# A change to a kernel

A Trainium2 kernel in raw Bass. Each change is traced through the code before it is run; then its result is given, and at the end why.

## The inputs

From the reference program:

~~~python
kernel_name = 'mk_decoder_preln_d2_seqx_r8_1da5e3'
~~~

The reference program's inputs, by name, type and shape:

~~~text
x: float32 [32, 64, 256]
ctx_2048: float32 [32, 64, 256]
L0_attn_wq_codes: float32 [256, 2048]
L0_attn_wq_scales: float32 [8, 2048]
L0_attn_bq: float32 [2048]
L0_attn_wk_codes: float32 [256, 2048]
L0_attn_wk_scales: float32 [8, 2048]
L0_attn_bk: float32 [2048]
L0_attn_wv_codes: float32 [256, 2048]
L0_attn_wv_scales: float32 [8, 2048]
L0_attn_bv: float32 [2048]
L0_attn_wo_codes: float32 [2048, 256]
L0_attn_wo_scales: float32 [64, 256]
L0_attn_bo: float32 [256]
L0_xattn_wq: float32 [256, 2048]
L0_xattn_wk: float32 [256, 512]
L0_xattn_wv: float32 [256, 512]
L0_xattn_wo: float32 [2048, 256]
L0_xattn_wk_ctx: float32 [256, 512]
L0_xattn_wv_ctx: float32 [256, 512]
L0_xattn_q_norm_w: float32 [128]
L0_xattn_k_norm_w: float32 [128]
L0_ffn_w_gate: float32 [256, 1024]
L0_ffn_w_up: float32 [256, 1024]
L0_ffn_w_down: float32 [1024, 256]
L1_attn_Wq: float32 [256, 256]
L1_attn_Wk: float32 [256, 64]
L1_attn_Wv: float32 [256, 64]
L1_attn_Wo: float32 [256, 256]
L1_ffn_gate_weight: float32 [32, 256]
L1_ffn_gate_up_proj: float32 [32, 192, 256]
L1_ffn_down_proj: float32 [32, 256, 96]
L1_ffn_similarity: float32 [32, 32]
~~~

## The kernel

This version passes the check below. Parts that the changes do not touch are left out, as marked.

~~~python
import numpy as np
from contextlib import ExitStack, contextmanager
import concourse.bass as bass
from concourse import mybir
F32 = mybir.dt.float32
F16 = mybir.dt.float16
I32 = mybir.dt.int32
BF16 = mybir.dt.bfloat16
ALU = mybir.AluOpType
ACT = mybir.ActivationFunctionType
AX = mybir.AxisListType
P = 128
B, S, D = 32, 64, 256
TOKENS = B * S
KD = D // P
TILES = TOKENS // P
SUBS = 4
STEPS = TILES // SUBS
TOK = SUBS * P
LN_EPS = 1e-5
class Tally:
    def __init__(self, core, name, per):
        self.sem = core.sem(name)
        self.per = per
    def at(self, i, k):
        return i * self.per + (self.per + k)
    def before(self, i, k):
        return i * self.per + k
# ... lines 29 to 55 left out
        self.ps = ctx.enter_context(nc.psum_tensor("ps", [P, 8, 512], F32))
# ... lines 57 to 59 left out
        self.ident = base.take([P, P], F32)
# ... lines 61 to 69 left out
    def sem(self, name):
        handle = self.nc.alloc_semaphore(name)
        self.sems.append(handle)
        return handle
# ... lines 74 to 81 left out
    step = min(CHUNK, src.shape[1])
    return [(src[:, c:c + step], *(p[:, c:c + step] for p in parts)) for c in range(0, src.shape[1], step)]
def stage_weights(core, sp, jobs, first):
    for j, (src, hi, lo) in enumerate(jobs, first):
# ... lines 86 to 90 left out
    for j, (src, hi, lo) in enumerate(jobs, first):
# ... lines 92 to 101 left out
    def step(instruction):
        nonlocal k
        instruction.then_inc(tally.sem, 1)
        k += 1
        dve.wait_ge(tally.sem, tally.at(i, k))
# ... lines 107 to 111 left out
        step(nc.vector.scalar_tensor_tensor(out=t, in0=out, scalar=-0.5, in1=v, op0=ALU.mult, op1=ALU.mult))
        step(nc.vector.tensor_tensor(u, t, out, ALU.mult))
        step(nc.vector.scalar_tensor_tensor(out=out, in0=u, scalar=1.5, in1=out, op0=ALU.add, op1=ALU.mult))
# ... lines 115 to 123 left out
def normalise(core, dve, out, tile):
    return core.nc.vector.tensor_scalar(out, core.x[:, tile, :], core.meanvar[:, tile, 0:1], core.rstd[:, tile, :],
                                        ALU.subtract, ALU.mult)
def spread(ap, n):
    return ap.unsqueeze(len(ap.shape)).broadcast_to([*ap.shape, n])
def steps(engine, body):
    body(0, lambda k: k >= 0)
    with engine.Fori(1, STEPS) as i:
        body(i, lambda k: True)
    body(STEPS, lambda k: k < 0)
def credit(eng, *tallies):
    for t in tallies:
        eng.sem_inc(t.sem, t.per)
def product(nc, out, stationary, moving, start, stop, group=True):
    pairs = [(a, b) for x, a in enumerate(stationary) for y, b in enumerate(moving) if x + y < 2]
    for n, (a, b) in enumerate(pairs):
        last = nc.tensor.matmul(out, a, b, start=start and n == 0, stop=stop and n == len(pairs) - 1,
                                skip_group_check=not group)
    return last
ATTN_HEADS, ATTN_HD = 16, 128
# ... lines 144 to 146 left out
ATTN_RING = 4
ATTN_RAWS = 4
ATTN_SMALL = 6 * 16
ATTN_PER_GROUP = 3 * KD + 1
# ... lines 151 to 167 left out
def attn_stage(core, w, jobs=(), first=0):
    nc, ps = core.nc, core.ps
    Q, K, V, SC, T, O, A = 0, 1, 2, 3, 4, 5, (6, 7)
    region = Region(core, AT_ATTN)
    sb = lambda shape, dt=F32: region.take(shape, dt)
    bias, bo = sb([P, 3, ATTN_HEADS]), sb([P, D])
    x_all = [sb([P, STEPS, KD, TOK], F16) for p in range(2)]
    xT = [sb([P, KD, TOK], F16) for p in range(2)]
    xnorm = sb([P, ATTN_RING, D])
# ... lines 177 to 185 left out
    sem = lambda name: core.sem("attn_" + name)
# ... lines 187 to 190 left out
    s_normed, s_turned, s_hi, s_lo, s_biased = (sem(c) for c in ("normed", "x_turned", "x_hi", "x_lo", "biased"))
    tally = lambda name, per: Tally(core, "attn_" + name, per)
# ... lines 193 to 200 left out
    turned = tally("probs_turned", ATTN_HEADS)
# ... lines 202 to 206 left out
    added = tally("added", SUBS)
# ... lines 208 to 311 left out
            def body(i, alive):
                for t in range(ATTN_HEADS):
                    h = t - 1
                    if alive(h):
                        act.wait_ge(shifted.sem, shifted.at(i, h + 1))
                        act.wait_ge(probs.sem, probs.at(i, 2 * h - 2))
                        nc.scalar.activation(e[:, h % 2], shift[:, h % 2], ACT.Exp, scale=ATTN_SCALE).then_inc(exped.sem, 1)
                    h = t - 3
                    if alive(h):
                        act.wait_ge(turned.sem, turned.at(i, h + 1))
                        act.wait_ge(mixed.sem, mixed.at(i, h - 1))
                        nc.scalar.activation(pT[:, h % 2, :], ps[:, T, :], ACT.Copy).then_inc(pT_kept.sem, 1)
                    if alive(t):
                        h, g, s = t, t // ATTN_GROUP, t % ATTN_GROUP
                        act.wait_ge(q_ready.sem, q_ready.at(i, h + 1))
                        act.wait_ge(scored.sem, scored.at(i, h - 1))
                        nc.scalar.activation(qT[:, h % 2, :], ps[:, Q, :], ACT.Identity, bias=bias[:, 0, h:h + 1]).then_inc(q_kept.sem, 1)
                        act.wait_ge(v_ready.sem, v_ready.at(i, t + 1))
                        act.wait_ge(mixed.sem, mixed.at(i, (g - 1) * ATTN_GROUP))
                        nc.scalar.activation(v[:, g % 2, s, :], ps[:, V, :], ACT.Copy).then_inc(v_kept.sem, 1)
                    h = t - 3
                    if alive(h):
                        hh = h % ATTN_HEADS
                        act.wait_ge(mixed.sem, mixed.at(i, h + 1))
                        act.wait_ge(projected.sem, projected.at(i, h - 1))
                        nc.scalar.activation(oT[0][:, h % 2, :], ps[:, O, :], ACT.Identity, bias=bias[:, 2, hh:hh + 1]).then_inc(o_hi.sem, 1)
# ... lines 338 to 456 left out
CROSS_TURNS = 2 + CROSS_KVH
# ... lines 458 to 474 left out
def cross_stage(core, w, jobs=(), first=0):
    nc, ps = core.nc, core.ps
    QP, KVP, TQ, SC, PT, O, ACC, LNB = range(8)
    tally = lambda name, per: Tally(core, "x_" + name, per)
    xn = tally("xn", SUBS)
    xn_turned = tally("xn_turned", SUBS)
    x_hi = tally("x_hi", SUBS)
# ... lines 482 to 491 left out
    turned, turn_kept = tally("turned", SUBS * CROSS_TURNS), tally("turn_kept", SUBS * CROSS_TURNS)
# ... lines 493 to 499 left out
    added = tally("added", SUBS)
    s_ctx = [core.sem("x_ctx0"), core.sem("x_ctx1")]
    s_const, s_tables = core.sem("x_const"), core.sem("x_tables")
    L_TURN, L_PROJ, L_ROPE, L_FLIP, L_SCORE, L_PROB, L_PTURN, L_MIX, L_OUT = 1, 4, 8, 9, 11, 12, 13, 14, 15
    region = Region(core, AT_CROSS)
    with ExitStack() as own:
        def sb(name, shape, dt):
            return region.take(shape, dt)
        xT = [sb(f"xT{p}", [P, 2, KD, P], F16) for p in range(2)]
        cT = [sb(f"cT{p}", [P, 2, KD, P], F16) for p in range(2)]
        xnorm = sb("xnorm", [P, 2, D], F32)
# ... lines 511 to 529 left out
        ident = sb("ident", [P, P], BF16)
# ... lines 531 to 533 left out
        def unit(t, lag):
            k = t - lag
            return k, k // CROSS_KVH, k % CROSS_KVH
# ... lines 537 to 543 left out
        def _(pe):
            credit(pe, xn_turned, kv_ready, q_ready, turned, scored, p_turned, mixed, projected)
            def body(i, alive):
# ... lines 547 to 625 left out
        def _(act):
            credit(act, x_hi, kv_kept, q_kept, squared, turn_kept, exped, pT_kept, o_hi)
            def body(i, alive):
# ... lines 629 to 688 left out
        def _(dve):
# ... lines 690 to 702 left out
            def body(i, alive):
# ... lines 704 to 822 left out
FFN_MEMBERS = 4
# ... lines 824 to 828 left out
        self.gate = [region.take([P, KD, FFN_FF], F16) for p in range(2)]
        self.up = [region.take([P, KD, FFN_FF], F16) for p in range(2)]
        self.down = [region.take([P, FFN_FFT, D], F16) for p in range(2)]
# ... lines 832 to 839 left out
def ffn_stage(core, w, jobs=(), first=0):
    nc, ps = core.nc, core.ps
    G, U, ACC, R = (0, 1), (2, 3), (4, 5), 6
    region = Region(core, AT_FFN)
    sb = lambda shape, dt=F32: region.take(shape, dt)
    xnorm = sb([P, SUBS, D])
    xT = [sb([P, 2, KD, TOK], F16) for p in range(2)]
    silu = sb([P, 2, TOK])
# ... lines 848 to 852 left out
    hT = [sb([P, FFN_MEMBERS, TOK], F16) for p in range(2)]
    sem = lambda name: core.sem("ffn_" + name)
    s_settled, s_normed, s_turned, s_xhi, s_xlo = (sem(c) for c in ("stats", "normed", "turned", "xhi", "xlo"))
    s_gate, s_up, s_silu, s_h, s_mag = (sem(c) for c in ("gate", "up", "silu", "h", "mag"))
    s_beats, s_votes, s_kept, s_hi, s_lo, s_down, s_added = (sem(c) for c in ("beats", "votes", "kept", "hi", "lo", "down", "added"))
    BEATS, VOTES = 4, 7
    with nc.Block() as block:
# ... lines 860 to 884 left out
        def _(dve):
# ... lines 886 to 890 left out
            def gated(k):
                dve.wait_ge(s_silu, k + 1)
                dve.wait_ge(s_up, k + 1)
                if k >= 2 * FFN_MEMBERS:
                    dve.wait_ge(s_hi, k - 2 * FFN_MEMBERS + 1)
                    dve.wait_ge(s_lo, k - 2 * FFN_MEMBERS + 1)
                nc.vector.tensor_tensor(h[:, k // FFN_MEMBERS % 2, k % FFN_MEMBERS], ps[:, U[k % 2], :], silu[:, k % 2], ALU.mult).then_inc(s_h, 1)
# ... lines 898 to 919 left out
            def keep(g):
                dve.wait_ge(s_votes, VOTES * (g + 1))
                dve.wait_ge(s_mag, FFN_MEMBERS * (g + 1))
                for f, (least, op) in enumerate(((2.0, ALU.is_ge), (1.0, ALU.is_ge), (0.0, ALU.is_ge), (1.0, ALU.is_le))):
                    hv = h[:, g % 2, f]
                    nc.vector.scalar_tensor_tensor(out=hv, in0=votes[:, f], scalar=least, in1=hv, op0=op, op1=ALU.mult).then_inc(s_kept, 1)
            def add(j):
                dve.wait_ge(s_down, FFN_FFT * (j + 1))
                for s in range(SUBS):
                    tile = core.x[:, j * SUBS + s, :]
                    nc.vector.tensor_tensor(tile, ps[:, ACC[s // 2], s % 2 * D:(s % 2 + 1) * D], tile, ALU.add).then_inc(s_added, 1)
# ... lines 931 to 988 left out
        def _(act):
            def x_hi(j, c):
                act.wait_ge(s_turned, KD * j + c + 1)
                if j >= 2:
                    act.wait_ge(s_up, FFN_FFT * (j - 1))
                nc.scalar.activation(xT[0][:, j % 2, c], ps[:, R, :], ACT.Copy).then_inc(s_xhi, 1)
# ... lines 995 to 1018 left out
CH_SETS, CH_RGS, CH_HALF = 8, 4, 4
# ... lines 1020 to 1040 left out
def channel_stage(core, keys):
    nc, ps = core.nc, core.ps
    A, T, O = (0, 2), (4, 5, 6), 7
    kp = keys.rows
    region = Region(core, (AT_CHANNEL_K[1], AT_CHANNEL[1]))
    sb = lambda shape, dt=F32: region.take(shape, dt)
    qp = sb([P, CH_RING, CH_SETS, D], F16)
    xnorm = sb([P, D])
# ... lines 1049 to 1059 left out
    sem = lambda name: core.sem("ch_" + name)
    pair = lambda name: [sem(name + "0"), sem(name + "1")]
    q_in, k_in, v_in, m_in, o_out, o_in, t_in, i_out = (pair(c) for c in ("q_in", "k_in", "v_in", "m_in", "o_out", "o_in", "t_in", "i_out"))
    s_norm, s_hi, s_lo, s_vset, s_ones, s_zero = (sem(c) for c in ("norm", "hi", "lo", "vset", "ones", "zero"))
# ... lines 1064 to 1073 left out
    def bank(user):
        return A[user % 2]
    with nc.Block() as block:
# ... lines 1077 to 1143 left out
        def _(pe):
# ... lines 1145 to 1160 left out
            for n in range(2 * CH_SLOTS + CH_C_LAG):
# ... lines 1162 to 1172 left out
                if 0 <= b < CH_SLOTS:
# ... lines 1174 to 1176 left out
                    done = b * CH_RGS + 2 * b_pair + 2 - len(T)
# ... lines 1178 to 1324 left out
def alibi_stage(core, w, keys):
    nc, ps = core.nc, core.ps
    LNB, QB, KB_, VB, SC, PT, O, ACC = range(8)
    tally = lambda name, per: Tally(core, "al_" + name, per)
    normed, x_lo = tally("normed", SUBS), tally("x_lo", SUBS)
    xn_turned, x_hi = tally("xn_turned", SUBS), tally("x_hi", SUBS)
# ... lines 1331 to 1337 left out
    projected, added = tally("projected", SUBS), tally("added", SUBS)
    s_const, s_zero = core.sem("al_const"), core.sem("al_zero")
# ... lines 1340 to 1344 left out
    sb = lambda name, shape, dt: region.take(shape, dt)
    xT = [sb(f"xT{p}", [P, 2, KD, P], F16) for p in range(2)]
    xnorm = sb("xnorm", [P, 2, D], F32)
# ... lines 1348 to 1357 left out
    def unit(t, lag):
        k = t - lag
        return k, k // ALIBI_PAIRS, k % ALIBI_PAIRS
    with nc.Block() as block:
# ... lines 1362 to 1380 left out
        def _(pe):
            credit(pe, xn_turned, q_ready, k_ready, v_ready, scored, p_turned, mixed, projected)
            def body(i, alive):
# ... lines 1384 to 1445 left out
        def _(act):
            credit(act, x_hi, q_kept, k_kept, v_kept, exped, pT_kept, o_hi)
            act.wait_ge(s_zero, 2)
            def body(i, alive):
# ... lines 1450 to 1489 left out
        def _(dve):
# ... lines 1491 to 1496 left out
            def body(i, alive):
                for t in range(ALIBI_UNITS):
# ... lines 1499 to 1503 left out
                    if alive(k):
# ... lines 1505 to 1507 left out
                        nc.vector.scalar_tensor_tensor(out=lg.rearrange("p (r g) k -> p r (g k)", r=2), in0=ps[:, SC, :].rearrange("p (r n) -> p r n", r=2),
                                                       scalar=ALIBI_SCALE, in1=bias.rearrange("p g k -> p (g k)").unsqueeze(1).broadcast_to([P, 2, ALIBI_KVH * S]),
                                                       op0=ALU.mult, op1=ALU.add).then_inc(biased.sem, 1)
# ... lines 1511 to 1513 left out
                        nc.vector.tensor_tensor(lg, lg, spread(top[:, k % 2, :], S), ALU.subtract).then_inc(shifted.sem, 1)
                    k, s, a = unit(t, L_TURN)
                    if alive(k) and a == 0:
                        dve.wait_ge(x_hi.sem, x_hi.at(i, s + 1))
                        nc.vector.tensor_tensor(xT[1][:, s % 2], ps[:, LNB, 0:D].rearrange("p (c q) -> p c q", c=KD),
                                                xT[0][:, s % 2], ALU.subtract).then_inc(x_lo.sem, 1)
                    k, s, a = unit(t, L_PROB)
                    if alive(k):
                        dve.wait_ge(exped.sem, exped.at(i, k + 1))
                        dve.wait_ge(probs.sem, probs.at(i, k - 1))
                        nc.vector.tensor_reduce(total[:, k % 2, :], e[:, k % 2], AX.X, ALU.add).then_inc(totalled.sem, 1)
# ... lines 1525 to 1527 left out
                    if alive(k):
                        dve.wait_ge(o_hi.sem, o_hi.at(i, k + 1))
                        nc.vector.tensor_tensor(oT[1][:, s % 2, a, :], ps[:, O, 0:P], oT[0][:, s % 2, a, :], ALU.subtract).then_inc(o_lo.sem, 1)
                    k, s, a = unit(t, L_OUT)
                    if alive(k) and a == ALIBI_PAIRS - 1:
                        dve.wait_ge(projected.sem, projected.at(i, s + 1))
                        tile = core.x[:, i * SUBS + s, :]
                        nc.vector.tensor_tensor(tile, ps[:, ACC, 0:D], tile, ALU.add).then_inc(added.sem, 1)
                        dve.wait_ge(added.sem, added.at(i, s + 1))
# ... lines 1537 to 1539 left out
        def _(pool):
            credit(pool, probs)
            nc.gpsimd.memset(keys.rows, 1.0).then_inc(s_ones, 1)
            def split_context(n):
# ... lines 1544 to 1548 left out
                nc.gpsimd.tensor_tensor(clo[:, n % 2], craw[:, n % 2], chi[:, n % 2], ALU.subtract).then_inc(c_lo, 1)
            for i in range(STEPS + 1):
                alive = (lambda k: k >= 0) if i == 0 else (lambda k: k < 0) if i == STEPS else (lambda k: True)
                for t in range(ALIBI_UNITS):
                    k, s, a = unit(t, L_PROB)
                    if alive(k):
                        pool.wait_ge(inverse.sem, inverse.at(i, k + 1))
                        pool.wait_ge(p_turned.sem, p_turned.at(i, k - 1))
                        nc.gpsimd.tensor_tensor(prob[:, k % 2], e[:, k % 2], spread(inv[:, k % 2, :], S), ALU.mult).then_inc(probs.sem, 1)
                    if t % 2 and i < STEPS:
                        split_context(i * SUBS + t // 2)
# ... lines 1560 to 1567 stand in the diff
        self.down = [region.take([P, MOE_UNITS, D], F16) for p in range(2)]
    def jobs(self, core):
        out = []
        for k in range(KD):
            out += chunks(core.ins["L1_ffn_gate_up_proj"][k * P:(k + 1) * P, :], [q[:, k, :] for q in self.up])
# ... lines 1573 to 1602 stand in the diff
    s4 = sb([P, SUBS])
    best8 = sb([P, SUBS, MOE_TOPK])
    at8 = sb([P, SUBS, MOE_TOPK], I32)
    at8f = sb([P, SUBS * MOE_TOPK])
    iota = sb([P, MOE_EXPERTS])
    hot = sb([P, SUBS * MOE_TOPK, MOE_EXPERTS])
    picked = sb([P, SUBS * MOE_TOPK, MOE_EXPERTS])
    hotT = sb([P, SUBS, P])
    simdiag = sb([P, P])
    unit_diag = sb([P, P])
    cand = sb([P, SUBS * MOE_SECOND, MOE_PRIMARY])
    prod = sb([P, MOE_SECOND, MOE_PRIMARY * MOE_EXPERTS])
    take = sb([P, SUBS * MOE_SECOND, MOE_PRIMARY])
    best = sb([P, SUBS * MOE_SECOND])
    keep = sb([P, SUBS * MOE_SECOND])
    rest = sb([P, SUBS * MOE_SECOND])
# ... lines 1619 to 1632 stand in the diff
            sp.dma_start(router_raw, core.ins["L1_ffn_gate_weight"].rearrange("(k p) e -> p k e", p=P)).then_inc(s_const, 16)
            sp.dma_start(iota, core.ins["iota"]).then_inc(s_const, 16)
            sp.dma_start(select, core.ins["select"]).then_inc(s_const, 16)
            sp.wait_ge(s_setup, 1)
            for m in range(MOE_SECOND):
# ... lines 1638 to 1744 stand in the diff
                dve.wait_ge(s_setup, 2)
                nc.vector.tensor_tensor(router[1], router_raw, router[0], ALU.subtract).then_inc(s_setup, 1)
                nc.vector.tensor_scalar(unit_diag, core.ident, -1.0, 1.0, ALU.mult, ALU.add).then_inc(s_setup, 1)
                dve.wait_ge(s_setup, 4)
                nc.vector.tensor_tensor(simdiag, simdiag, unit_diag, ALU.mult).then_inc(s_setup, 1)
# ... lines 1750 to 1760 stand in the diff
                for s in range(SUBS):
                    dve.sem_inc(core.passed, 1)
# ... lines 1763 to 1783 stand in the diff
                step(nc.vector.tensor_tensor(take, cand, spread(best, MOE_PRIMARY), ALU.is_ge))
                for j in range(MOE_PRIMARY):
# ... lines 1786 to 1792 stand in the diff
                step(nc.vector.tensor_reduce(extra, take.rearrange("p (s m) j -> p s j m", s=SUBS), AX.X, ALU.add))
                step(nc.vector.tensor_tensor(coef[:, :, 0:MOE_PRIMARY], best8[:, :, 0:MOE_PRIMARY], extra, ALU.add))
# ... lines 1795 to 1874 stand in the diff
        attn = AttnWeights(Region(core, AT_ATTN_W))
        cross = CrossWeights(Region(core, AT_CROSS_W))
        ffn_region = Region(core, AT_FFN_W)
        ffn, alibi = FfnWeights(ffn_region), AlibiWeights(ffn_region)
        moe = MoeWeights(Region(core, AT_MOE_W))
        keys = ChannelKeys(core)
        later = [cross.jobs(core), ffn.jobs(core) + alibi.jobs(core), moe.jobs(core)]
        first = [sum(len(j) for j in later[:n]) for n in range(3)]
        with core.stage():
            attn_stage(core, attn, later[0], first[0])
        with core.stage():
            cross_stage(core, cross, later[1], first[1])
# ... lines 1887 to 1894 left out
def constants():
# ... lines 1896 to 1910 left out
    select = (row[:, None] % MOE_EXPERTS == column[None]) & (row[:, None] < 2 * MOE_EXPERTS)
# ... lines 1912 to 1953 left out
~~~

## The check

Each version is built for the chip and then run in the instruction-level simulator with its race detector on. The run must end, and the outputs must be finite and agree with the reference within bounds. A version can fail by a data race, a semaphore race, a deadlock, NaN or inf, wrong values, a read of memory that it has not written, or a refusal by the build. The simulator fills memory that was never written with NaN and refuses most reads of bytes that still belong to an earlier tile. The race detector takes semaphore waits and drains, with what follows from them, as order. Queue order serves between TensorE's matmuls and transposes, except in the row-tile case below; on another engine it does not order a compute instruction's write after an earlier compute instruction's read, whatever the distance. It also counts as data races, when nothing orders them, two engines on one PSUM bank and 32-partition quadrant, reads included; two matmuls from different row tiles of one tiling mode into one bank and quadrant; and two Pool instructions in which different Q7 cores both read or both write the same 16 partitions, the cores being counted from each operand's start partition. A wait on an engine's compute instruction covers its earlier compute instructions. Most reads of SBUF or PSUM bytes last written under another tensor's name are refused, padding included.

## Change 1, to the kernel above

~~~diff
--- before.py
+++ after.py
@@ -1560,8 +1560,11 @@
 MOE_EXPERTS, MOE_TOPK, MOE_PRIMARY, MOE_FF = 32, 8, 4, 96
 MOE_SECOND = MOE_TOPK - MOE_PRIMARY
 MOE_UNITS = MOE_EXPERTS * MOE_FF // P
+MOE_ALL = STEPS * MOE_UNITS
 MOE_THRESHOLD = 0.5
-MOE_FRONT = 16
+MOE_AHEAD = 14
+MOE_HELD = 18
+MOE_ROUTE_FIRST, MOE_ROUTE_AT = 11, 8
 class MoeWeights:
     def __init__(self, region):
         self.up = [region.take([P, KD, MOE_UNITS * 2 * P], F16) for p in range(2)]
@@ -1573,30 +1576,23 @@
         src = core.ins["L1_ffn_down_proj"].rearrange("f u d -> f (u d)")
         out += chunks(src, [q.rearrange("f u d -> f (u d)") for q in self.down])
         return out
+def moe_schedule():
+    backs, done = [], 0
+    for n in range(MOE_ALL + 2):
+        ready = min(n, MOE_ALL)
+        take = 0 if n < MOE_AHEAD else min(2, ready - done)
+        backs.append(list(range(done, done + take)))
+        done += take
+    assert done == MOE_ALL
+    backs.append([])
+    return backs
 def moe_stage(core, w):
     nc, ps = core.nc, core.ps
     G, U, CW, ACC, R = (0, 1), (2, 3), 4, (5, 6), 7
-    tally = lambda name, per: Tally(core, "moe_" + name, per)
-    normed = tally("normed", SUBS)
-    xn_turned, next_hi, next_lo = tally("xn_turned", KD), tally("next_hi", KD), tally("next_lo", KD)
-    routed = tally("routed", 1)
-    rexp = tally("rexp", 1)
-    route = tally("route", 44)
-    sec_turned, sec_kept, similar = tally("sec_turned", 1), tally("sec_kept", 1), tally("similar", 1)
-    cw_turned, cw_hi, cw_lo = tally("cw_turned", 1), tally("cw_hi", 1), tally("cw_lo", 1)
-    moved = tally("moved", 3)
-    gate_ready, up_ready, cw_ready = (tally(c, MOE_UNITS) for c in ("gate_ready", "up_ready", "cw_ready"))
-    silu_ready = tally("silu_ready", MOE_UNITS)
-    gated, weighed = tally("gated", MOE_UNITS), tally("weighed", MOE_UNITS)
-    h_hi, h_lo = tally("h_hi", MOE_UNITS), tally("h_lo", MOE_UNITS)
-    down = tally("down", MOE_UNITS)
-    added = tally("added", SUBS)
-    s_const, s_out, s_setup = core.sem("moe_const"), core.sem("out"), core.sem("moe_setup")
     region = Region(core, AT_MOE)
     sb = lambda shape, dt=F32: region.take(shape, dt)
     xnorm = sb([P, SUBS, D])
-    nextT = [sb([P, KD, TOK], F16) for p in range(2)]
-    xT = [sb([P, KD, TOK], F16) for p in range(2)]
+    xT = [sb([P, 2, KD, TOK], F16) for p in range(2)]
     router = [sb([P, KD, MOE_EXPERTS], F16) for p in range(2)]
     router_raw = sb([P, KD, MOE_EXPERTS])
     pr = sb([P, SUBS, MOE_EXPERTS])
@@ -1619,14 +1615,26 @@
     coef = sb([P, SUBS, MOE_TOPK])
     extra = sb([P, SUBS, MOE_PRIMARY])
     comb = sb([P, SUBS, MOE_EXPERTS])
-    cwn = sb([P, TOK], F16)
-    cwT = sb([P, TOK], F16)
+    cwT = sb([P, 2, TOK], F16)
     select = sb([P, MOE_UNITS, P], F16)
     silu = sb([P, 2, TOK])
-    h = sb([P, 2, TOK])
-    hT = [sb([P, 2, TOK], F16) for p in range(2)]
-    def unit(t, lag):
-        return t - lag
+    h = sb([P, MOE_HELD, TOK])
+    hT = [sb([P, 4, TOK], F16) for p in range(2)]
+    sem = lambda name: core.sem("moe_" + name)
+    s_const, s_out, s_setup = sem("const"), sem("out"), sem("setup")
+    s_normed, s_turned, s_xhi, s_xlo = (sem(c) for c in ("normed", "turned", "xhi", "xlo"))
+    s_routed, s_rexp, s_route, s_sec, s_sec_kept, s_similar = (sem(c) for c in ("routed", "rexp", "route", "sec", "sec_kept", "similar"))
+    s_cwturned, s_cwhi, s_cwlo = (sem(c) for c in ("cwturned", "cwhi", "cwlo"))
+    s_gate, s_up, s_silu, s_gated = (sem(c) for c in ("gate", "up", "silu", "gated"))
+    s_cw, s_weighed, s_hi, s_lo, s_down, s_added = (sem(c) for c in ("cw", "weighed", "hi", "lo", "down", "added"))
+    backs = moe_schedule()
+    def route_steps(n):
+        out = []
+        for j in range(STEPS):
+            first = (-3, MOE_ROUTE_FIRST)[j] if j < 2 else (j - 1) * MOE_UNITS + MOE_ROUTE_AT
+            if 0 <= n - first < 15:
+                out.append((j, n - first))
+        return out
     with nc.Block() as block:
         @block.sync
         def _(sp):
@@ -1638,107 +1646,143 @@
                 r = slice(m * MOE_EXPERTS, (m + 1) * MOE_EXPERTS)
                 sp.dma_start(simdiag[r, r], core.ins["L1_ffn_similarity"]).then_inc(s_const, 16)
             out = core.out.rearrange("(t p) d -> p t d", p=P)
-            for i in range(STEPS):
-                sp.wait_ge(added.sem, added.at(i, SUBS))
-                sp.dma_start(out[:, i * SUBS:(i + 1) * SUBS, :], core.x[:, i * SUBS:(i + 1) * SUBS, :]).then_inc(s_out, 16)
+            for j in range(STEPS):
+                sp.wait_ge(s_added, SUBS * (j + 1))
+                sp.dma_start(out[:, j * SUBS:(j + 1) * SUBS, :], core.x[:, j * SUBS:(j + 1) * SUBS, :]).then_inc(s_out, 16)
             sp.wait_ge(s_out, 16 * STEPS)
         @block.tensor
         def _(pe):
-            credit(pe, xn_turned, routed, sec_turned, similar, cw_turned, gate_ready, up_ready, cw_ready, down)
-            def body(i, alive):
-                for t in range(MOE_UNITS):
-                    if alive(t) and t in (1, 2):
-                        c = t - 1
-                        pe.wait_ge(normed.sem, normed.at(i, SUBS))
-                        pe.wait_ge(next_lo.sem, next_lo.at(i, c))
-                        pe.wait_ge(cw_lo.sem, cw_lo.at(i, 0))
-                        for s in range(SUBS):
-                            last = nc.tensor.transpose(ps[:, R, s * P:(s + 1) * P], xnorm[:, s, c * P:(c + 1) * P], core.ident)
-                        last.then_inc(xn_turned.sem, 1)
-                    if alive(t) and t == 4:
-                        pe.wait_ge(s_setup, 6)
-                        pe.wait_ge(next_lo.sem, next_lo.at(i, KD))
-                        for s in range(SUBS):
-                            for c in range(KD):
-                                last = product(nc, ps[:, R, s * MOE_EXPERTS:(s + 1) * MOE_EXPERTS], [q[:, c, s * P:(s + 1) * P] for q in nextT],
-                                               [q[:, c, :] for q in router], c == 0, c == KD - 1)
-                        last.then_inc(routed.sem, 1)
-                    if alive(t) and t == 8:
-                        pe.wait_ge(route.sem, route.at(i, MOE_R_HOT))
-                        for s in range(SUBS):
-                            last = nc.tensor.transpose(ps[:, R, s * P:(s + 1) * P], hot[:, s * MOE_TOPK + MOE_PRIMARY:(s + 1) * MOE_TOPK, :].rearrange("p m e -> p (m e)"), core.ident)
-                        last.then_inc(sec_turned.sem, 1)
-                    if alive(t) and t == 9:
-                        pe.wait_ge(sec_kept.sem, sec_kept.at(i, 1))
-                        for s in range(SUBS):
-                            last = nc.tensor.matmul(ps[:, R, s * P:(s + 1) * P], hotT[:, s, :], simdiag, start=True, stop=True)
-                        last.then_inc(similar.sem, 1)
-                    if alive(t) and t == 14:
-                        pe.wait_ge(route.sem, route.at(i, route.per))
-                        for s in range(SUBS):
-                            last = nc.tensor.transpose(ps[0:MOE_EXPERTS, R, s * P:(s + 1) * P], comb[:, s, :], core.ident)
-                        last.then_inc(cw_turned.sem, 1)
-                    e = unit(t, MOE_FRONT)
-                    if alive(e):
-                        if e % MOE_UNITS == 0:
-                            pe.wait_ge(moved.sem, moved.at(i, 3))
-                        pe.wait_ge(silu_ready.sem, silu_ready.at(i, e - 1))
-                        pe.wait_ge(gated.sem, gated.at(i, e - 1))
-                        ee = e % MOE_UNITS
-                        for off, bank, ready in ((0, G, gate_ready), (P, U, up_ready)):
-                            for c in range(KD):
-                                col = ee * 2 * P + off
-                                last = product(nc, ps[:, bank[e % 2], :], [q[:, c, col:col + P] for q in w.up], [q[:, c, :] for q in xT],
-                                               c == 0, c == KD - 1)
-                            last.then_inc(ready.sem, 1)
-                        pe.wait_ge(weighed.sem, weighed.at(i, e))
-                        nc.tensor.matmul(ps[:, CW, :], select[0:2 * MOE_EXPERTS, ee, :], cwT[0:2 * MOE_EXPERTS, :], start=True, stop=True).then_inc(cw_ready.sem, 1)
-                    e = unit(t, MOE_FRONT + 2)
-                    if alive(e):
-                        ee = e % MOE_UNITS
-                        pe.wait_ge(h_lo.sem, h_lo.at(i, e + 1))
-                        if ee == 0:
-                            pe.wait_ge(added.sem, added.at(i, 0))
-                        for s in range(SUBS):
-                            last = product(nc, ps[:, ACC[s // 2], s % 2 * D:(s % 2 + 1) * D], [q[:, e % 2, s * P:(s + 1) * P] for q in hT],
-                                           [q[:, ee, :] for q in w.down], ee == 0 and s % 2 == 0, ee == MOE_UNITS - 1, group=False)
-                        last.then_inc(down.sem, 1)
-            steps(pe, body)
+            def route(j, t):
+                if t in (1, 2):
+                    c = t - 1
+                    pe.wait_ge(s_normed, SUBS * (j + 1))
+                    pe.wait_ge(s_xlo, KD * j + c)
+                    pe.wait_ge(s_cwlo, j)
+                    for s in range(SUBS):
+                        last = nc.tensor.transpose(ps[:, R, s * P:(s + 1) * P], xnorm[:, s, c * P:(c + 1) * P], core.ident)
+                    last.then_inc(s_turned, 1)
+                if t == 4:
+                    pe.wait_ge(s_setup, 6)
+                    pe.wait_ge(s_xlo, KD * (j + 1))
+                    for s in range(SUBS):
+                        for c in range(KD):
+                            last = product(nc, ps[:, R, s * MOE_EXPERTS:(s + 1) * MOE_EXPERTS], [q[:, j % 2, c, s * P:(s + 1) * P] for q in xT],
+                                           [q[:, c, :] for q in router], c == 0, c == KD - 1)
+                    last.then_inc(s_routed, 1)
+                if t == 8:
+                    pe.wait_ge(s_route, MOE_R_ALL * j + MOE_R_HOT)
+                    for s in range(SUBS):
+                        last = nc.tensor.transpose(ps[:, R, s * P:(s + 1) * P], hot[:, s * MOE_TOPK + MOE_PRIMARY:(s + 1) * MOE_TOPK, :].rearrange("p m e -> p (m e)"), core.ident)
+                    last.then_inc(s_sec, 1)
+                if t == 9:
+                    pe.wait_ge(s_sec_kept, j + 1)
+                    for s in range(SUBS):
+                        last = nc.tensor.matmul(ps[:, R, s * P:(s + 1) * P], hotT[:, s, :], simdiag, start=True, stop=True)
+                    last.then_inc(s_similar, 1)
+                if t == 14:
+                    pe.wait_ge(s_route, MOE_R_ALL * (j + 1))
+                    for s in range(SUBS):
+                        last = nc.tensor.transpose(ps[0:MOE_EXPERTS, R, s * P:(s + 1) * P], comb[:, s, :], core.ident)
+                    last.then_inc(s_cwturned, 1)
+            def project(n, off, bank, ready):
+                j, ee = n // MOE_UNITS, n % MOE_UNITS
+                col = ee * 2 * P + off
+                for c in range(KD):
+                    last = product(nc, ps[:, bank[n % 2], :], [q[:, c, col:col + P] for q in w.up], [q[:, j % 2, c, :] for q in xT], c == 0, c == KD - 1)
+                last.then_inc(ready, 1)
+            def weigh(b):
+                j, ee = b // MOE_UNITS, b % MOE_UNITS
+                if ee == 0:
+                    pe.wait_ge(s_cwlo, j + 1)
+                pe.wait_ge(s_weighed, b)
+                nc.tensor.matmul(ps[:, CW, :], select[0:2 * MOE_EXPERTS, ee, :], cwT[0:2 * MOE_EXPERTS, j % 2, :], start=True, stop=True).then_inc(s_cw, 1)
+            def down(b):
+                j, ee = b // MOE_UNITS, b % MOE_UNITS
+                pe.wait_ge(s_lo, b + 1)
+                if ee == 0:
+                    pe.wait_ge(s_added, SUBS * j)
+                for s in range(SUBS):
+                    last = product(nc, ps[:, ACC[s // 2], s % 2 * D:(s % 2 + 1) * D], [q[:, b % 4, s * P:(s + 1) * P] for q in hT],
+                                   [q[:, ee, :] for q in w.down], ee == 0 and s % 2 == 0, ee == MOE_UNITS - 1, group=False)
+                last.then_inc(s_down, 1)
+            for t in (1, 2):
+                route(0, t)
+            for n in range(MOE_ALL + 3):
+                for j, t in route_steps(n):
+                    if j > 0:
+                        route(j, t)
+                if n < MOE_ALL:
+                    if n % MOE_UNITS == 0:
+                        pe.wait_ge(s_xlo, KD * (n // MOE_UNITS + 1))
+                    if n >= 2:
+                        pe.wait_ge(s_silu, n - 1)
+                    project(n, 0, G, s_gate)
+                for b in backs[n][0:1]:
+                    weigh(b)
+                if n < MOE_ALL:
+                    if n >= 2:
+                        pe.wait_ge(s_gated, n - 1)
+                    project(n, P, U, s_up)
+                for b in backs[n][1:2]:
+                    weigh(b)
+                for j, t in route_steps(n):
+                    if j == 0:
+                        route(j, t)
+                if n >= 1:
+                    for b in backs[n - 1]:
+                        down(b)
         @block.scalar
         def _(act):
-            credit(act, next_hi, rexp, sec_kept, cw_hi, silu_ready, h_hi)
-            def body(i, alive):
-                for t in range(MOE_UNITS):
-                    if alive(t) and t in (1, 2):
-                        c = t - 1
-                        act.wait_ge(xn_turned.sem, xn_turned.at(i, c + 1))
-                        act.wait_ge(moved.sem, moved.at(i, 0))
-                        nc.scalar.activation(nextT[0][:, c, :], ps[:, R, :], ACT.Copy).then_inc(next_hi.sem, 1)
-                    if alive(t) and t == 5:
-                        act.wait_ge(route.sem, route.at(i, MOE_R_SHIFT))
-                        nc.scalar.activation(pr, pr, ACT.Exp).then_inc(rexp.sem, 1)
-                    if alive(t) and t == 8:
-                        act.wait_ge(sec_turned.sem, sec_turned.at(i, 1))
-                        nc.scalar.activation(hotT, ps[:, R, :].rearrange("p (s q) -> p s q", s=SUBS), ACT.Copy).then_inc(sec_kept.sem, 1)
-                    if alive(t) and t == 14:
-                        act.wait_ge(cw_turned.sem, cw_turned.at(i, 1))
-                        nc.scalar.activation(cwn[0:MOE_EXPERTS, :], ps[0:MOE_EXPERTS, R, :], ACT.Copy).then_inc(cw_hi.sem, 1)
-                    e = unit(t, MOE_FRONT + 1)
-                    if alive(e):
-                        act.wait_ge(weighed.sem, weighed.at(i, e + 1))
-                        act.wait_ge(down.sem, down.at(i, e - 1))
-                        nc.scalar.activation(hT[0][:, e % 2, :], h[:, e % 2, :], ACT.Copy).then_inc(h_hi.sem, 1)
-                    e = unit(t, MOE_FRONT)
-                    if alive(e):
-                        act.wait_ge(gate_ready.sem, gate_ready.at(i, e + 1))
-                        act.wait_ge(gated.sem, gated.at(i, e - 1))
-                        nc.scalar.activation(silu[:, e % 2, :], ps[:, G[e % 2], :], ACT.Silu).then_inc(silu_ready.sem, 1)
-            steps(act, body)
+            def x_hi(j, c):
+                act.wait_ge(s_turned, KD * j + c + 1)
+                if j >= 2:
+                    act.wait_ge(s_up, MOE_UNITS * (j - 1))
+                nc.scalar.activation(xT[0][:, j % 2, c, :], ps[:, R, :], ACT.Copy).then_inc(s_xhi, 1)
+            def route(j, t):
+                if t in (1, 2):
+                    x_hi(j, t - 1)
+                if t == 5:
+                    act.wait_ge(s_route, MOE_R_ALL * j + MOE_R_SHIFT)
+                    nc.scalar.activation(pr, pr, ACT.Exp).then_inc(s_rexp, 1)
+                if t == 8:
+                    act.wait_ge(s_sec, j + 1)
+                    nc.scalar.activation(hotT, ps[:, R, :].rearrange("p (s q) -> p s q", s=SUBS), ACT.Copy).then_inc(s_sec_kept, 1)
+                if t == 14:
+                    act.wait_ge(s_cwturned, j + 1)
+                    if j >= 2:
+                        act.wait_ge(s_cw, MOE_UNITS * (j - 1))
+                    nc.scalar.activation(cwT[0:MOE_EXPERTS, j % 2, :], ps[0:MOE_EXPERTS, R, :], ACT.Copy).then_inc(s_cwhi, 1)
+            def hi(b):
+                act.wait_ge(s_weighed, b + 1)
+                if b >= 4:
+                    act.wait_ge(s_down, b - 3)
+                nc.scalar.activation(hT[0][:, b % 4, :], h[:, b % MOE_HELD, :], ACT.Copy).then_inc(s_hi, 1)
+            for t in (1, 2):
+                route(0, t)
+            for n in range(MOE_ALL + 2):
+                for j, t in route_steps(n):
+                    if j > 0:
+                        route(j, t)
+                if n < MOE_ALL:
+                    act.wait_ge(s_gate, n + 1)
+                    if n >= 2:
+                        act.wait_ge(s_gated, n - 1)
+                    nc.scalar.activation(silu[:, n % 2, :], ps[:, G[n % 2], :], ACT.Silu).then_inc(s_silu, 1)
+                for j, t in route_steps(n):
+                    if j == 0:
+                        route(j, t)
+                for b in backs[n]:
+                    hi(b)
         @block.vector
         def _(dve):
             settle(core, dve, "moe")
-            credit(dve, normed, next_lo, route, cw_lo, moved, gated, weighed, h_lo, added)
             nc.vector.memset(simdiag, 0.0).then_inc(s_setup, 1)
+            done = 0
+            def step(instruction):
+                nonlocal done
+                done += 1
+                instruction.then_inc(s_route, 1)
+                dve.wait_ge(s_route, done)
             def set_up():
                 dve.wait_ge(s_const, 16 * 7)
                 nc.vector.tensor_copy(router[0], router_raw).then_inc(s_setup, 1)
@@ -1750,11 +1794,11 @@
                 dve.wait_ge(s_setup, 5)
                 nc.vector.tensor_tensor(simdiag, simdiag, core.ident, ALU.add).then_inc(s_setup, 1)
                 dve.wait_ge(s_setup, 6)
-            def router_first(i, step):
+            def router_first():
                 lg = ps[:, R, 0:SUBS * MOE_EXPERTS].rearrange("p (s e) -> p s e", s=SUBS)
                 step(nc.vector.tensor_reduce(s4, lg, AX.X, ALU.max))
                 step(nc.vector.tensor_tensor(pr, lg, spread(s4, MOE_EXPERTS), ALU.subtract))
-            def router_choose(i, step):
+            def router_choose():
                 step(nc.vector.tensor_reduce(s4, pr, AX.X, ALU.add))
                 step(nc.vector.reciprocal(s4, s4))
                 step(nc.vector.tensor_tensor(pr, pr, spread(s4, MOE_EXPERTS), ALU.mult))
@@ -1763,21 +1807,21 @@
                     step(nc.vector.max(best8[:, s, :], pr[:, s, :]))
                     dve.sem_inc(core.passed, 1)
                     step(nc.vector.max_index(at8[:, s, :].bitcast(mybir.dt.uint32), best8[:, s, :], pr[:, s, :]))
-            def router_hot(i, step):
+            def router_hot():
                 step(nc.vector.tensor_copy(at8f, at8.rearrange("p s k -> p (s k)").bitcast(mybir.dt.uint32)))
                 step(nc.vector.tensor_tensor(hot, iota.unsqueeze(1).broadcast_to([P, SUBS * MOE_TOPK, MOE_EXPERTS]), spread(at8f, MOE_EXPERTS), ALU.is_equal))
-            def router_weights(i, step):
+            def router_weights():
                 step(nc.vector.tensor_reduce(s4, best8, AX.X, ALU.add))
                 step(nc.vector.tensor_scalar(s4, s4, 1e-12, None, ALU.max))
                 step(nc.vector.reciprocal(s4, s4))
                 step(nc.vector.tensor_tensor(best8, best8, spread(s4, MOE_TOPK), ALU.mult))
-            def router_similar(i, s, step):
+            def router_similar(s):
                 sim = ps[:, R, s * P:(s + 1) * P].rearrange("p (m e) -> p m e", m=MOE_SECOND)
                 pv = prod.rearrange("p m (j e) -> p m j e", j=MOE_PRIMARY)
                 step(nc.vector.tensor_tensor(pv, sim.unsqueeze(2).broadcast_to([P, MOE_SECOND, MOE_PRIMARY, MOE_EXPERTS]),
                                              hot[:, s * MOE_TOPK:s * MOE_TOPK + MOE_PRIMARY, :].unsqueeze(1).broadcast_to([P, MOE_SECOND, MOE_PRIMARY, MOE_EXPERTS]), ALU.mult))
                 step(nc.vector.tensor_reduce(cand[:, s * MOE_SECOND:(s + 1) * MOE_SECOND, :], pv, AX.X, ALU.add))
-            def router_combine(i, step):
+            def router_combine():
                 step(nc.vector.tensor_reduce(best, cand, AX.X, ALU.max))
                 step(nc.vector.tensor_scalar(keep, best, MOE_THRESHOLD, None, ALU.is_lt))
                 step(nc.vector.tensor_scalar(rest, keep, -1.0, 1.0, ALU.mult, ALU.add))
@@ -1786,7 +1830,7 @@
                     step(nc.vector.tensor_tensor(take[:, :, j], take[:, :, j], rest, ALU.mult))
                     if j < MOE_PRIMARY - 1:
                         step(nc.vector.tensor_tensor(rest, rest, take[:, :, j], ALU.subtract))
-            def router_weigh(i, step):
+            def router_weigh():
                 second = best8[:, :, MOE_PRIMARY:MOE_TOPK]
                 t4 = take.rearrange("p (s m) j -> p s m j", s=SUBS)
                 step(nc.vector.tensor_tensor(t4, t4, spread(second, MOE_PRIMARY), ALU.mult))
@@ -1795,80 +1839,78 @@
                 step(nc.vector.tensor_tensor(coef[:, :, MOE_PRIMARY:MOE_TOPK], second, keep.rearrange("p (s m) -> p s m", s=SUBS), ALU.mult))
                 step(nc.vector.tensor_tensor(picked, hot, spread(coef.rearrange("p s k -> p (s k)"), MOE_EXPERTS), ALU.mult))
                 step(nc.vector.tensor_reduce(comb, picked.rearrange("p (s k) e -> p s e k", s=SUBS), AX.X, ALU.add))
-            def body(i, alive):
-                done = 0
-                def step(instruction):
-                    nonlocal done
-                    done += 1
-                    instruction.then_inc(route.sem, 1)
-                    dve.wait_ge(route.sem, route.at(i, done))
-                for t in range(MOE_UNITS):
-                    if alive(t) and t == 0:
-                        for s in range(SUBS):
-                            if s == 0:
-                                dve.wait_ge(xn_turned.sem, xn_turned.at(i, 0))
-                            normalise(core, dve, xnorm[:, s, :], i * SUBS + s).then_inc(normed.sem, 1)
-                    if alive(t) and t in (1, 2):
-                        c = t - 1
-                        dve.wait_ge(next_hi.sem, next_hi.at(i, c + 1))
-                        nc.vector.tensor_tensor(nextT[1][:, c, :], ps[:, R, :], nextT[0][:, c, :], ALU.subtract).then_inc(next_lo.sem, 1)
-                    if alive(t) and not alive(-1) and t == 3:
-                        set_up()
-                    if alive(t) and t == 4:
-                        dve.wait_ge(routed.sem, routed.at(i, 1))
-                        router_first(i, step)
-                        assert done == MOE_R_SHIFT
-                    if alive(t) and t == 6:
-                        dve.wait_ge(rexp.sem, rexp.at(i, 1))
-                        router_choose(i, step)
-                    if alive(t) and t == 7:
-                        router_hot(i, step)
-                        assert done == MOE_R_HOT
-                    if alive(t) and t == 8:
-                        router_weights(i, step)
-                    if alive(t) and t in (10, 11):
-                        dve.wait_ge(similar.sem, similar.at(i, 1))
-                        for s in range(2 * (t - 10), 2 * (t - 9)):
-                            router_similar(i, s, step)
-                    if alive(t) and t == 12:
-                        router_combine(i, step)
-                    if alive(t) and t == 13:
-                        router_weigh(i, step)
-                        assert done == route.per, done
-                    if alive(t) and t == 14:
-                        dve.wait_ge(cw_hi.sem, cw_hi.at(i, 1))
-                        nc.vector.tensor_tensor(cwn[MOE_EXPERTS:2 * MOE_EXPERTS, :], ps[0:MOE_EXPERTS, R, :], cwn[0:MOE_EXPERTS, :], ALU.subtract).then_inc(cw_lo.sem, 1)
-                    if alive(t) and t == MOE_FRONT:
-                        dve.wait_ge(cw_ready.sem, cw_ready.at(i, 0))
-                        dve.wait_ge(cw_lo.sem, cw_lo.at(i, 1))
-                        for q in range(2):
-                            nc.vector.tensor_copy(xT[q], nextT[q]).then_inc(moved.sem, 1)
-                        nc.vector.tensor_copy(cwT[0:2 * MOE_EXPERTS, :], cwn[0:2 * MOE_EXPERTS, :]).then_inc(moved.sem, 1)
-                    e = unit(t, MOE_FRONT)
-                    if alive(e):
-                        hv = h[:, e % 2, :]
-                        dve.wait_ge(silu_ready.sem, silu_ready.at(i, e + 1))
-                        dve.wait_ge(up_ready.sem, up_ready.at(i, e + 1))
-                        dve.wait_ge(h_hi.sem, h_hi.at(i, e - 1))
-                        nc.vector.tensor_tensor(hv, ps[:, U[e % 2], :], silu[:, e % 2, :], ALU.mult).then_inc(gated.sem, 1)
-                    e = unit(t, MOE_FRONT + 1)
-                    if alive(e):
-                        dve.wait_ge(h_hi.sem, h_hi.at(i, e + 1))
-                        nc.vector.tensor_tensor(hT[1][:, e % 2, :], h[:, e % 2, :], hT[0][:, e % 2, :], ALU.subtract).then_inc(h_lo.sem, 1)
-                    e = unit(t, MOE_FRONT)
-                    if alive(e):
-                        hv = h[:, e % 2, :]
-                        dve.wait_ge(gated.sem, gated.at(i, e + 1))
-                        dve.wait_ge(cw_ready.sem, cw_ready.at(i, e + 1))
-                        nc.vector.tensor_tensor(hv, ps[:, CW, :], hv, ALU.mult).then_inc(weighed.sem, 1)
-                    e = unit(t, MOE_FRONT + 2)
-                    if alive(e) and e % MOE_UNITS == MOE_UNITS - 1:
-                        dve.wait_ge(down.sem, down.at(i, e + 1))
-                        for s in range(SUBS):
-                            tile = core.x[:, (i - 1) * SUBS + s, :]
-                            nc.vector.tensor_tensor(tile, ps[:, ACC[s // 2], s % 2 * D:(s % 2 + 1) * D], tile, ALU.add).then_inc(added.sem, 1)
-            steps(dve, body)
-MOE_R_SHIFT, MOE_R_HOT = 2, 15
+            def route(j, t):
+                if t == 0:
+                    dve.wait_ge(s_turned, KD * j)
+                    for s in range(SUBS):
+                        normalise(core, dve, xnorm[:, s, :], j * SUBS + s).then_inc(s_normed, 1)
+                if t in (1, 2):
+                    c = t - 1
+                    dve.wait_ge(s_xhi, KD * j + c + 1)
+                    nc.vector.tensor_tensor(xT[1][:, j % 2, c, :], ps[:, R, :], xT[0][:, j % 2, c, :], ALU.subtract).then_inc(s_xlo, 1)
+                if t == 3 and j == 0:
+                    set_up()
+                if t == 4:
+                    dve.wait_ge(s_routed, j + 1)
+                    router_first()
+                    assert done == MOE_R_ALL * j + MOE_R_SHIFT
+                if t == 6:
+                    dve.wait_ge(s_rexp, j + 1)
+                    router_choose()
+                if t == 7:
+                    router_hot()
+                    assert done == MOE_R_ALL * j + MOE_R_HOT
+                if t == 8:
+                    router_weights()
+                if t in (10, 11):
+                    dve.wait_ge(s_similar, j + 1)
+                    for s in range(2 * (t - 10), 2 * (t - 9)):
+                        router_similar(s)
+                if t == 12:
+                    router_combine()
+                if t == 13:
+                    router_weigh()
+                    assert done == MOE_R_ALL * (j + 1), done
+                if t == 14:
+                    dve.wait_ge(s_cwhi, j + 1)
+                    nc.vector.tensor_tensor(cwT[MOE_EXPERTS:2 * MOE_EXPERTS, j % 2, :], ps[0:MOE_EXPERTS, R, :], cwT[0:MOE_EXPERTS, j % 2, :], ALU.subtract).then_inc(s_cwlo, 1)
+            def gated(n):
+                dve.wait_ge(s_silu, n + 1)
+                dve.wait_ge(s_up, n + 1)
+                if n >= MOE_HELD:
+                    dve.wait_ge(s_hi, n - MOE_HELD + 1)
+                    dve.wait_ge(s_lo, n - MOE_HELD + 1)
+                nc.vector.tensor_tensor(h[:, n % MOE_HELD, :], ps[:, U[n % 2], :], silu[:, n % 2, :], ALU.mult).then_inc(s_gated, 1)
+            def weigh(b):
+                hv = h[:, b % MOE_HELD, :]
+                dve.wait_ge(s_gated, b + 1)
+                dve.wait_ge(s_cw, b + 1)
+                nc.vector.tensor_tensor(hv, ps[:, CW, :], hv, ALU.mult).then_inc(s_weighed, 1)
+            def lo(b):
+                dve.wait_ge(s_hi, b + 1)
+                nc.vector.tensor_tensor(hT[1][:, b % 4, :], h[:, b % MOE_HELD, :], hT[0][:, b % 4, :], ALU.subtract).then_inc(s_lo, 1)
+            def add(j):
+                dve.wait_ge(s_down, MOE_UNITS * (j + 1))
+                for s in range(SUBS):
+                    tile = core.x[:, j * SUBS + s, :]
+                    nc.vector.tensor_tensor(tile, ps[:, ACC[s // 2], s % 2 * D:(s % 2 + 1) * D], tile, ALU.add).then_inc(s_added, 1)
+            for t in (0, 1, 2):
+                route(0, t)
+            for n in range(MOE_ALL + 3):
+                for j, t in route_steps(n):
+                    route(j, t)
+                for b in backs[n][0:1]:
+                    weigh(b)
+                if n < MOE_ALL:
+                    gated(n)
+                for b in backs[n][1:2]:
+                    weigh(b)
+                for b in backs[n]:
+                    lo(b)
+                for b in (backs[n - 1] if n else []):
+                    if b % MOE_UNITS == MOE_UNITS - 1:
+                        add(b // MOE_UNITS)
+MOE_R_SHIFT, MOE_R_HOT, MOE_R_ALL = 2, 15, 44
 def build(nc, ins, out):
     with ExitStack() as ctx:
         core = Core(nc, ctx, ins, out)
~~~

### Trace

1. The diff, hunk by hunk.
 - Constants: adds MOE_ALL = 4·24 = 96, MOE_AHEAD 14, MOE_HELD 18, MOE_ROUTE_FIRST 11 and MOE_ROUTE_AT 8.
 - `moe_schedule` is new. The tallies go. `nextT`, `xT` become one two-slot `xT`, and `cwn`, `cwT` become one two-slot `cwT`. `h` grows to 18 slots and `hT` to 4.
 - There are 26 plain semaphores and a `route_steps` table.
 - SP: output waits use `s_added`.
 - PE: unrolled over 99 trips, banks G 0,1, U 2,3, CW 4, ACC 5,6, R 7.
 - ACT: unrolled over 98 trips.
 - DVE: `credit` and the `moved` copies go; `step` counts over the whole stage. Router helpers lose `i` and `step`.
 - MOE_R_ALL = 44 is added.

2. Space. Bytes per partition: `h` goes from 4,096 to 36,864 and `hT` from 4,096 to 8,192. `xT` stays 8,192 in place of 4,096+4,096, and `cwT` stays 2,048 in place of 1,024+1,024. Growth is 36,864. The stage total is about 85,904. `MoeWeights` is 49,152+24,576 = 73,728, and `core.x` is 16,384. Together that is 176,016, under the roughly 208 KiB the Trainium skill gives as usable. The bounds of `AT_MOE` are left out, so this cannot be closed further.

3. Schedule. For n<14 nothing is taken. n=14 gives [0,1], n=15 [2,3], n=25 [22,23], n=26 [24,25] (ready 26). Then n=27 gives [26], one per trip, to n=96 [95]; n=97 takes 0. `done` is 96, so the assert holds. With the append the length is 99, so PE and DVE index 0..98 legally, and ACT uses 0..97.

4. Route trips. j=0: first −3, t=3..14 at n=0..11, with t=0,1,2 in the prologues (PE and ACT 1,2; DVE 0,1,2). j=1: n=11..25. j=2: n=32..46. j=3: n=56..70. Units of j begin at n=24j, after t=2 at 13, 34, 58. `weigh(24)` falls at n=26, after t=14 at n=25; `weigh(48)` is at n=49 after 46, and `weigh(72)` at n=73 after 70.

5. Can the j=0 route deadlock, since DVE runs it before `gated(n)` but PE after U(n)? At n=1 DVE waits `s_routed` 1. PE issues G(1), U(1) with no wait and then the router after `s_setup` 6, which DVE reached at n=0. At n=3 DVE waits `s_rexp`; ACT gives it at n=2 after silu(2), which needs `s_gated` 1 from n=0. At n=7 `s_similar` comes from PE n=6, whose U(6) needs `s_gated` 5, DVE n=4. At n=11 DVE waits `s_cwhi`; PE's U(11) needs `s_gated` 10 (n=9), and ACT's silu(11) the same. Every edge points backwards, so no cycle.

6. Same question for j=1. PE at n=12 waits `s_normed` 8, which DVE gives at n=11 after `s_turned` 2, and `s_cwlo` 1 from DVE n=11. PE n=15 waits `s_xlo` 4, DVE n=13. ACT n=16 waits `s_route` 46, DVE n=15. PE n=19 waits 59, DVE n=18; PE n=25 waits 88, DVE n=24. No PE route waits on DVE work that follows the blocked projection.

7. Two backs a trip, n=14: PE `weigh(0)`, U(14), then `weigh(1)` waiting `s_weighed` 1. DVE runs weigh(0), gated(14), weigh(1), lo(0), lo(1), in matching order. ACT's hi(0), hi(1) wait `s_weighed` 1, 2. PE down(0), down(1) come at n=15 on `s_lo` 1, 2. At n=16 hi(4) and hi(5) wait `s_down` 1 and 2, supplied at n=15. At n=26 hi(25) waits 22; down(21) ran at n=25. At n=27 hi(26) waits 23, from n=26. This runs.

8. Is a slot of `h` overwritten early? `gated(18)` waits `s_hi` and `s_lo` ≥ 1, both met at n=14. At n=26 it needs 9 with 24 finished; at n=95 it needs 78. `s_lo` on DVE covers the DVE read and `s_hi` the ACT read, and weigh's in-place write precedes hi by `s_weighed`. The `hT` halves: hi waits `s_down` b−3, and lo inherits this through `s_hi`. Ordered.

9. `xT` slot 0 for j=2: `act.wait_ge(s_up, MOE_UNITS * (j - 1))` is 24, whose increment sits on up(23). PE matmuls complete in order, so gate and router reads are covered, and the DVE write follows `s_xhi`. DVE's own read in lo for j=0 is ahead, because PE waited `s_xlo` 2. j=3 waits 48 the same way.

10. `cwT`: j=2 at n=46 waits `s_cw` 24, the last reader of slot 0. Rows 32..63 are written by DVE after `s_cwhi`. PE reads 64 rows after `s_cwlo`, so both halves exist before the first read. `select` reaches PE through DVE's `s_const` 112 (7 DMAs: three plus four) and then `s_setup` 6.

11. Bank R: the next transposes wait `s_cwlo` j and `s_xlo`, so ACT and DVE reads are over. Router writes wait `s_xlo` 2(j+1). t=8 waits the 15th step, t=9 `s_sec_kept`, and t=14 all 44 steps, which include the similarity reads. G bank n%2 waits `s_silu` n−1, U waits `s_gated` n−1, CW waits `s_weighed` b. `silu` slots wait `s_gated` n−1. No bank is shared by two unordered engines.

12. ACC: down(24) at n=27 waits `s_added` 4. DVE's add(0) is at n=26 after lo(25) and needs `s_down` 24, from PE n=26. The start flag at ee 0, s even clears the bank; s odd then overwrites cleared columns, which the PSUM rules of the Trainium skill allow for disjoint columns. Last: PE n=97 down(95), DVE n=97 add(3), and SP sees 16.

13. DVE state: `step` waits its own running count, up to 176. The asserts 2, 15, 44 shift by 44j as written. `xnorm` rewrite waits `s_turned` 2j. `hot` and `comb` rewrites follow `s_similar` and `s_cwhi` of the previous j. `hotT` by ACT waits `s_sec` j+1, later on PE than the previous similarity matmuls. Each compute semaphore has a single incrementing engine, so no threshold can be met by mixed increments. Removing `credit` fits, since thresholds now start at 0; clearing between stages lies in left-out lines.

14. Weighing: no cycle, race or stale read was found. The riskiest new access is DVE's write of `h[:, n % MOE_HELD, :]`, closed by `dve.wait_ge(s_hi, n - MOE_HELD + 1)` and its `s_lo` twin. The residual risk is the unseen bound of `AT_MOE` against 36 KiB of growth. The forecast is a pass.

Verdict before the run: it passes the check (chance of passing: 80 in 100).

### Result

The version passed the check. It also gave the right result on a Trainium2 chip.

## Why change 1 passed

A near version deadlocked:

~~~text
DeadlockException: Deadlock detected!
simulate(): machine quiescent with 39 timeline(s) still parked — deadlock:
  core 0 I-20236: parked on SemWait { wait: SyncWait { sync_type: semaphore, id: 130, ant_name: Some("moe_added"), wait_mode: sem_ge_imm, wait_value: Some(4), wait_reg: None }, receive_overhead_ns: 0 }
  core 0 I-20422: parked on SemWait { wait: SyncWait { sync_type: semaphore, id: 120, ant_name: Some("moe_cwlo"), wait_mode: sem_ge_imm, wait_value: Some(1), wait_reg: None }, receive_overhead_ns: 29 }
~~~

From that version to this one:

~~~diff
--- before.py
+++ after.py
@@ -1565,5 +1565,5 @@
 MOE_AHEAD = 14
 MOE_HELD = 18
-MOE_ROUTE_AT = 8
+MOE_ROUTE_FIRST, MOE_ROUTE_AT = 11, 8
 class MoeWeights:
     def __init__(self, region):
@@ -1632,5 +1632,5 @@
         out = []
         for j in range(STEPS):
-            first = -3 if j == 0 else (j - 1) * MOE_UNITS + MOE_ROUTE_AT
+            first = (-3, MOE_ROUTE_FIRST)[j] if j < 2 else (j - 1) * MOE_UNITS + MOE_ROUTE_AT
             if 0 <= n - first < 15:
                 out.append((j, n - first))
~~~

The riskiest place is where tile group 1's routing starts while group 0's is still running. Both share bank R, so PE's `route(j, t)` for t of 1 or 2 has `pe.wait_ge(s_cwlo, j)`. For j=1 that needs `s_cwlo` at 1, which DVE raises only in `route(0, 14)`, after ACT's `s_cwhi` and PE's own `s_cwturned`.

`route_steps` puts group 0's t=14 at n=11, since its first trip is −3. This version starts group 1 at `MOE_ROUTE_FIRST` = 11, so its t=1 comes at n=12 and PE has already issued the comb transposes.

The near version used `(j - 1) * MOE_UNITS + MOE_ROUTE_AT`, which is 8 for j=1. PE then met t=1 at n=9 and waited for an increment that depends on its own later instructions at n=11. That is a cycle through one in-order queue.

The message shows a wait on `moe_cwlo` for 1. Only PE waits on that semaphore, in `route` and in `weigh`, and its first wait for 1 is this one at n=9, since `weigh(0)` comes at n=14. `moe_added` for 4 is then SP's output wait, a consequence, since PE's own wait for it comes at n=27. The message names no engines. The rule comes from the code: a wait must not depend on work placed later on its own queue.

The trace in hindsight. The forecast was right. Step 6 decided it: it placed PE's group 1 transposes at n=12 and their `s_cwlo` 1 at DVE n=11. Steps 4, 5 and 7 support it, and their trips recount correctly. 

Step 2 left the bounds of `AT_MOE` open; the passing build and run show no harm from the growth, though the lines that bound the region are not printed. Step 13 left the clearing between stages to lines left out; the passing run settles that for these thresholds in the simulator. The chip run also gave the right result.

To carry over. When a change unrolls and overlaps iterations that share a PSUM bank, list the trip of each wait and of the work that raises it on the same queue. Check that the second iteration's first wait lies after the first iteration's step on that queue that it depends on.
